# A change to a kernel

A Trainium2 kernel in raw Bass. Each change is traced through the code before it is run; then its result is given, and at the end why.

## The inputs

From the reference program:

~~~python
kernel_name = 'mk_decoder_postln_d2_seqx_r8_5cd9e2'
~~~

The reference program's inputs, by name, type and shape:

~~~text
x: float32 [32, 64, 128]
ctx_1024: float32 [32, 64, 128]
L0_attn_ln1_g: float32 [128]
L0_attn_ln1_b: float32 [128]
L0_attn_ln2_g: float32 [128]
L0_attn_ln2_b: float32 [128]
L0_attn_W1: float32 [128, 512]
L0_attn_b1: float32 [512]
L0_attn_W2: float32 [512, 128]
L0_attn_b2: float32 [128]
L0_xattn_Wq: float32 [128, 128]
L0_xattn_bq: float32 [128]
L0_xattn_Wk: float32 [128, 128]
L0_xattn_bk: float32 [128]
L0_xattn_Wv: float32 [128, 128]
L0_xattn_bv: float32 [128]
L0_xattn_Wo: float32 [128, 128]
L0_xattn_bo: float32 [128]
L0_ffn_wg: float32 [128, 8]
L0_ffn_w1: float32 [8, 128, 512]
L0_ffn_b1: float32 [8, 512]
L0_ffn_w2: float32 [8, 512, 128]
L0_ffn_b2: float32 [8, 128]
L1_attn_W_write: float32 [128, 128]
L1_attn_W_read: float32 [128, 128]
L1_attn_decay: float32 []
L1_attn_log_alpha: float32 []
L1_xattn_w: float32 [128]
L1_xattn_u: float32 [128]
L1_ffn_attention_mask: float32 [4, 1, 512, 512]
L1_ffn_position_ids: int32 [4, 512]
L1_ffn_router_w: float32 [128, 1]
L1_ffn_router_b: float32 [1]
L1_ffn_wq: float32 [128, 128]
L1_ffn_wk: float32 [128, 128]
L1_ffn_wv: float32 [128, 128]
L1_ffn_wo: float32 [128, 128]
L1_ffn_w1: float32 [128, 512]
L1_ffn_w2: float32 [512, 128]
L1_ffn_ln1: float32 [128]
L1_ffn_ln2: float32 [128]
~~~

## The kernel

This version passes the check below. Parts that the changes do not touch are left out, as marked.

~~~python
from contextlib import ExitStack
import numpy as np
import concourse.bass as bass
from concourse import mybir
F32 = mybir.dt.float32
BF16 = mybir.dt.bfloat16
I32 = mybir.dt.int32
ALU = mybir.AluOpType
ACT = mybir.ActivationFunctionType
AX = mybir.AxisListType.X
B, S, D = 32, 64, 128
T = B * S
P = 128
NT = T // P
NQ = NT // 4
H, HD = 16, 8
F = 512
FC = F // P
E, TOPK = 8, 2
CAP = TOPK * ((T + E - 1) // E)
LN_EPS = 1e-5
RMS_EPS = 1e-6
NEG = -1e30
KEEP = int(0.125 * S)
NSEL = KEEP - 1
BPS = P // KEEP
NS = B // BPS
BT = NT // NS
VW = 2 * (HD + 1)
def constants():
# ... lines 31 to 36 left out
    W = 16
    ok = (k[None] <= pos[:, None]) & (k[None] >= pos[:, None] - (W - 1)) & (k[None] <= 2 * pos[:, None] - (W - 1))
    c["window"] = np.where(ok, 0.0, NEG)
    npad = np.where(pos < W - 1, np.minimum(pos + 1, W - 1 - pos), 0)
# ... lines 41 to 48 left out
    same = seq[:, None] == seq[None, :]
    c["same_seq"] = same
    c["same_seq_before"] = same & (p[None, :] < p[:, None])
    c["row_index"] = np.tile(p[None, :], (P, 1))
    c["decay_steps"] = np.maximum(p[None, :] - 1 - p[:, None], 0)
    c["causal"] = same & (p[None, :] > p[:, None]) & (pos[:, None] > 0)
    c["steps"] = np.tile(np.maximum(k - 1.0, 0.0)[None], (P, 8))
    c["carry"] = np.tile((k > 0)[None], (P, 8))
    c["first_choice"] = np.tile(E - np.arange(E)[None], (P, 1))
    c["expert_base"] = np.tile((CAP * np.arange(E))[None], (P, 1))
    c["spare"] = E * CAP + P * np.arange(TOPK * NT)[None] + p[:, None]
    c["slot_base"] = KEEP * ((2 * np.arange(NT)[None] + seq[:, None]) % BPS) + 1
    sp, sk = p % 64, k
    c["slot_block"] = np.where((sp[:, None] // KEEP == sk[None] // KEEP) & (sk[None] % KEEP < NSEL), 0.0, NEG)
    c["inv_freq"] = np.tile((1.0 / np.float32(10000.0) ** (np.arange(0, HD, 2, dtype=np.float32) / np.float32(HD)))[None], (P, 1))
    c["scan_carry"] = np.tile((np.arange(2 * NT) > 0)[None], (P, E))
    at, cols = {}, []
    n = 0
    for name, a in c.items():
        a = np.asarray(a, np.float32)
        at[name] = (n, a.shape[1])
        n += a.shape[1]
        cols.append(a)
    return at, np.ascontiguousarray(np.concatenate(cols, 1))
CONST_AT, CONST = constants()
def build(nc, io):
    with ExitStack() as ctx:
        def sb(name, shape, dt=F32):
            return ctx.enter_context(nc.sbuf_tensor(name, [P] + shape, dt))
        def sem(name):
            return ctx.enter_context(nc.semaphore(name))
        x_tok = sb("x_tok", [NT, D])
        x_side = sb("x_side", [NT, D])
        work = sb("work", [NT, D])
# ... lines 83 to 85 left out
        q_diag = sb("q_diag", [NT, 2, P])
        k_comp = sb("k_comp", [NT, 2, S])
        v_pair = sb("v_pair", [B, H // 2, VW])
# ... lines 89 to 97 left out
        stats = sb("stats", [NT, 6])
        mv = sb("mv", [NT, 2])
# ... lines 100 to 102 left out
        con = sb("con", [CONST.shape[1]])
        ident_bf = sb("ident_bf", [P], BF16)
        mask_bf = sb("mask_bf", [2, S], BF16)
        rows = sb("rows", [8, D])
# ... lines 107 to 110 left out
        wk = sb("wk", [D])
        wv = sb("wv", [D])
        wo = sb("wo", [D])
        wg = sb("wg", [E])
        mw1 = sb("mw1", [E, F])
        mw2 = sb("mw2", [E, FC, D])
        mb1 = sb("mb1", [E, FC])
        mb2 = sb("mb2", [E, D])
        hT = sb("hT", [2, FC, 512])
        hT_flat = hT[:, :, :, :].rearrange("p a f n -> p (a f n)")
        wcomb = sb("wcomb", [4 * P])
        decay = sb("decay", [P])
        seq_mask = sb("seq_mask", [3, P])
        pos_i = sb("pos_i", [NT], I32)
        w_pos = sb("w_pos", [2, NT])
        fqkv = sb("fqkv", [3 * D])
        wqkv = sb("wqkv", [3 * D])
        fwo = sb("fwo", [D])
        fw1 = sb("fw1", [F])
# ... lines 130 to 138 left out
        ROUTE = {"onehot": 0, "logits": 256, "eq": 384, "gate": 512, "tot": 640, "run": 896, "at": 1152, "m0": 1408,
                 "m1": 1424, "c": 1440, "e": 1456, "gt": 1472, "tie": 1488, "ge": 1504}
        place = sb("place", [2, TOPK * NT], I32)
        expert_in = nc.dram_tensor("expert_in", (E * CAP + TOPK * T, D), F32, kind="Internal").ap()
        expert_out = nc.dram_tensor("expert_out", (E * CAP, D), F32, kind="Internal").ap()
        def expert_x(e):
            return q_diag[:, 2 * e:2 * e + 2].rearrange("p t g n -> p (t g) n")
        def expert_y(e):
            return probsT[:, e % 2, 0:512].rearrange("p (t d) -> p t d", d=D)
        def fetched(k, t):
            return x_side[:, t] if k == 0 else k_comp[:, t].rearrange("p g s -> p (g s)")
        def route(name, n):
            return routing[:, ROUTE[name]:ROUTE[name] + n]
        def sel(t):
            return mw1[:, t // 4, (t % 4) * P:(t % 4 + 1) * P]
        def selT(t):
            return mw1[:, 4 + t // 4, (t % 4) * P:(t % 4 + 1) * P]
        def rope_z(g, which, half):
            at = 3072 + g * 512 + which * 256 + half * P
            return hT_flat[:, at:at + P]
        def scrap(i):
            return probsT[:, :, :].rearrange("p a n -> p (a n)")[:, i * P:(i + 1) * P]
        def seqs(ap):
            return ap.rearrange("p (b s) -> p b s", s=S)
        def rec_b(q, i):
            return hT[:, q % 2, i]
        def con_at(name):
            a, n = CONST_AT[name]
            return con[:, a:a + n]
        ident = con_at("ident")
        COL = {"bq": 0, "bk": 2, "b1": 4, "u": 8, "w": 9, "ln1": 10, "ln2": 11, "router": 12, "decay": 13,
               "log_alpha": 14, "router_b": 15, "half_alpha": 16, "log_gamma": 17, "ed": 18, "eg": 19, "t": 20, "t2": 21, "t3": 22}
        def col(name, n=1):
            return cols[:, COL[name]:COL[name] + n]
        bank = ctx.enter_context(nc.psum_tensor("bank", [P, 8, 512], F32))
        s_con = sem("s_con")
        s_x = sem("s_x")
        s_attn_in = sem("s_attn_in")
        s_w = sem("s_w")
        s_w2 = sem("s_w2")
        s_out = sem("s_out")
        s_setup = sem("s_setup")
        stage_end = sem("stage_end")
        s_dve = sem("s_dve")
        s_pool = sem("s_pool")
        s_act = sem("s_act")
        s_pe = sem("s_pe")
        def names(stage, *what):
            return {n: sem(f"{stage}_{n}") for n in what}
        class Chain:
            def __init__(self, eng, s):
                self.eng, self.s, self.n = eng, s, 0
            def mark(self, ins):
                self.n += 1
                ins.then_inc(self.s, 1)
                return self.n
            def wait(self, n):
                self.eng.wait_ge(self.s, n)
            def __call__(self, ins):
                self.wait(self.mark(ins))
        def end_stage(eng, n):
            eng.drain().then_inc(stage_end, 1)
            eng.wait_ge(stage_end, 4 * n)
        ATT = ("spread", "scores", "shifted", "exp", "transposed", "evacuated", "weighted", "taken", "seeded", "max", "pad")
        att = {s: names(s, *(ATT if s == "cross" else ATT[:-2])) for s in ("self", "cross", "slots")}
        LNS = ("stats", "rstd", "y", "yT", "yT_out")
        norm_sems = names("norm", *LNS)
        ln = {s: {**norm_sems, "tiles": NT * i, "quads": NQ * i}
              for i, s in enumerate(("ln1", "ln3", "ln4", "ln5", "ln6", "ln7", "ln8"))}
# ... lines 208 to 218 left out
        s_lin = names("lin", "w", "w_sb", "consts", "one_plus", "scores", "masked", "v", "v_sb", "read", "taken")
        s_rec = names("rec", "ready", "rates", "exp", "ekv", "sum", "tok", "taken")
        s_sel = names("sel", "weights", "wcol", "rows", "ranked", "sel", "half", "half_sb", "gathered", "turned", "selT", "back")
        s_slot = names("slot", "squares", "rms", "hn", "pe", "act", "angle", "trig", "rope", "keys", "values")
        block = ctx.enter_context(nc.Block())
        def head_view(ap):
            return ap.rearrange("p (h k) -> p h k", k=S)
        def o_view(i):
            return bank[:, 6 + i % 2, 0:H * (HD + 1)].rearrange("p (h e) -> p h e", e=HD + 1)
        def att_spread(pool, s, n):
            hm = con_at("head_of_row")[:, None, :, None].to_broadcast([P, 2, 8, S])
            for i in range(n):
                if i >= 2:
                    pool.wait_ge(s["scores"], i - 1)
                nc.gpsimd.tensor_tensor(k_heads[:, i % 2], k_comp[:, i, :, None, :].to_broadcast([P, 2, 8, S]),
                                        hm, ALU.mult).then_inc(s["spread"], 1)
        def att_pe(pe, s, n, mask_lhs, mask_of, seed):
            def scores(i):
                pe.wait_ge(s["spread"], i + 1)
                seeded = seed and i >= 2
                if seeded:
                    pe.wait_ge(s["seeded"], i - 1)
                for g in (0, 1):
                    out = bank[:, 2 * (i % 2) + g, :]
                    last = nc.tensor.matmul(out, q_diag[:, i, g], k_heads[:, i % 2, g].rearrange("p h k -> p (h k)"),
                                            start=not seeded, stop=seeded, skip_group_check=seeded)
                    if not seeded:
                        last = nc.tensor.matmul(out, mask_lhs, mask_of(i), start=False, stop=True)
                last.then_inc(s["scores"], 1)
            def turn(i):
                pe.wait_ge(s["exp"], i + 1)
                if i >= 1:
                    pe.wait_ge(s["evacuated"], i)
                for hp in range(H // 2):
                    last = nc.tensor.transpose(bank[:, 4 + hp // 4, (hp % 4) * P:(hp % 4 + 1) * P],
                                               probs[:, i % 2, hp * P:(hp + 1) * P], ident)
                last.then_inc(s["transposed"], 1)
            def weigh(i):
                pe.wait_ge(s["evacuated"], i + 1)
                if i >= 2:
                    pe.wait_ge(s["taken"], i - 1)
                for b in (0, 1):
                    for hp in range(H // 2):
                        at = hp * P + b * S
                        last = nc.tensor.matmul(bank[b * S:(b + 1) * S, 6 + i % 2, hp * VW:(hp + 1) * VW],
                                                probsT[:, i % 2, at:at + S], v_pair[:, 2 * i + b, hp],
                                                start=True, stop=True)
                last.then_inc(s["weighted"], 1)
            for i in range(n + 2):
                if i < n:
                    scores(i)
                if 1 <= i <= n:
                    turn(i - 1)
                if i >= 2:
                    weigh(i - 2)
        def att_act(act, s, n, pad, mask):
            def put_mask(i):
                act.wait_ge(s["shifted"], i - 1)
                nc.scalar.copy(bank[:, 2 * (i % 2):2 * (i % 2) + 2, :].rearrange("p a (h k) -> p (a h) k", k=S),
                               mask[:, None, :].to_broadcast([P, H, S])).then_inc(s["seeded"], 1)
            def evac(i):
                act.wait_ge(s["transposed"], i + 1)
                if i >= 2:
                    act.wait_ge(s["weighted"], i - 1)
                nc.scalar.copy(probsT[:, i % 2], bank[:, 4:6, :].rearrange("p a n -> p (a n)")).then_inc(s["evacuated"], 1)
            for i in range(n):
                if i >= 1:
                    evac(i - 1)
                if 1 <= i < n - 1:
                    put_mask(i + 1)
                if pad:
                    act.wait_ge(s["max"], i + 1)
                    if i >= 4:
                        act.wait_ge(s["taken"], i - 3)
                    nc.scalar.activation(pad_exp[:, i % 4], neg_max0[:, i % 4], ACT.Exp).then_inc(s["pad"], 1)
                act.wait_ge(s["shifted"], i + 1)
                nc.scalar.activation(probs[:, i % 2], probs[:, i % 2], ACT.Exp).then_inc(s["exp"], 1)
            evac(n - 1)
        def att_dve(dve, s, n, pad, link):
            def step(i, j):
                if i is not None:
                    m, capped = neg_max[:, i % 2], neg_cap[:, i % 2]
                    sc = bank[:, 2 * (i % 2):2 * (i % 2) + 2, :].rearrange("p a (h k) -> p (a h) k", k=S)
                    dve.wait_ge(s["scores"], i + 1)
                    have_m = link.mark(nc.vector.tensor_reduce(m, sc, AX, ALU.max, negate=True))
                if j is not None:
                    d, r = denom[:, j % 2], r_denom[:, j % 2]
                    sums = o_view(j)[:, :, HD]
                    dve.wait_ge(s["weighted"], j + 1)
                    if pad:
                        dve.wait_ge(s["pad"], j + 1)
                        have_d = link.mark(nc.vector.scalar_tensor_tensor(
                            d, pad_exp[:, j % 4], con_at("npad"), sums, ALU.mult, ALU.add))
                    else:
                        have_r = link.mark(nc.vector.reciprocal(r, sums))
                if i is not None:
                    link.wait(have_m)
                    if pad:
                        if i >= 4:
                            dve.wait_ge(s["pad"], i - 3)
                        nc.vector.tensor_scalar(neg_max0[:, i % 4], m, 0.0, None, ALU.min).then_inc(s["max"], 1)
                        have_m = link.mark(nc.vector.tensor_scalar(capped, m, con_at("pad_ceiling"), None, ALU.min))
                        m = capped
                if j is not None and pad:
                    link.wait(have_d)
                    have_r = link.mark(nc.vector.reciprocal(r, d))
                if i is not None:
                    link.wait(have_m)
                    if i >= 2:
                        dve.wait_ge(s["transposed"], i - 1)
                    nc.vector.tensor_tensor(head_view(probs[:, i % 2]), sc, m[:, :, None].to_broadcast([P, H, S]),
                                            ALU.add).then_inc(s["shifted"], 1)
                if j is not None:
                    link.wait(have_r)
                    nc.vector.tensor_tensor(work[:, j].rearrange("p (h d) -> p h d", d=HD), o_view(j)[:, :, 0:HD],
                                            r[:, :, None].to_broadcast([P, H, HD]), ALU.mult).then_inc(s["taken"], 1)
            for i in range(n + 3):
                step(i if i < n else None, i - 3 if i >= 3 else None)
        def ln_stats(s, t):
            def f(link):
                link(nc.vector.bn_stats(stats[:, t], work[:, t]))
                nc.vector.bn_aggr(mv[:, t], stats[:, t]).then_inc(s["stats"], 1)
            return f
        def ln_apply(dve, s, t, out):
            dve.wait_ge(s["rstd"], s["quads"] + t // 4 + 1)
            return nc.vector.tensor_scalar(out, work[:, t], mv[:, t, 0:1], rstd[:, t:t + 1], ALU.subtract, ALU.mult)
        def ln_dve(dve, s, link, head, tail, lag=8):
            summed, told = {}, {}
            for t in range(NT + lag):
                if t < NT:
                    summed[t] = link.mark(head(t))
                if 1 <= t <= NT:
                    link.wait(summed[t - 1])
                    told[t - 1] = link.mark(nc.vector.bn_stats(stats[:, t - 1], work[:, t - 1]))
                if 2 <= t <= NT + 1:
                    link.wait(told[t - 2])
                    nc.vector.bn_aggr(mv[:, t - 2], stats[:, t - 2]).then_inc(s["stats"], 1)
                if t >= lag:
                    tail(t - lag)
        def rstd_of(pool, s, q, link, eps=LN_EPS):
            t = 4 * q
            pool.wait_ge(s["stats"], s["tiles"] + t + 4)
            link(nc.gpsimd.tensor_scalar(var_e[:, t:t + 4], mv[:, t:t + 4, 1], eps, None, ALU.add))
            nc.gpsimd.tensor_tensor(rstd[:, t:t + 4], var_e[:, t:t + 4], neg_half[:, t:t + 4], ALU.pow).then_inc(s["rstd"], 1)
        def ln_pool(pool, s, link, eps=LN_EPS):
            for q in range(NQ):
                rstd_of(pool, s, q, link, eps)
        def ln_pe(pe, s, quad, src):
            bk = 6 + quad % 2
            if s["quads"] + quad >= 2:
                pe.wait_ge(s["yT_out"], s["quads"] + quad - 1)
            for j in range(4):
                t = 4 * quad + j
                pe.wait_ge(s["y"], s["tiles"] + t + 1)
                last = nc.tensor.transpose(bank[:, bk, j * P:(j + 1) * P], src[:, t], ident)
            last.then_inc(s["yT"], 1)
        def ln_act(act, s, quad):
            act.wait_ge(s["yT"], s["quads"] + quad + 1)
            nc.scalar.copy(xT[:, quad * 512:(quad + 1) * 512], bank[:, 6 + quad % 2, :]).then_inc(s["yT_out"], 1)
        LOADS = ((rows[:, :, :], "rows"), (cols[:, 0:16], "cols"), (aw1[:, :], "L0_attn_W1"),
                 (aw2[:, :, :], "L0_attn_W2"), (wq[:, :], "wq"), (wk[:, :], "wk"), (wv[:, :], "wv"),
                 (wo[:, :], "wo"), (wg[:, :], "L0_ffn_wg"), (ctxT[:, :], "ctxT"), (mw1[:, :, :], "mw1"),
                 (mw2[:, :, :, :], "mw2"), (mb1[:, :, :], "mb1"), (mb2[:, :, :], "mb2"),
                 (wcomb[:, 0:2 * P], "w_read_write"), (seq_mask[:, :, :], "seq_mask"), (pos_i[:, :], "pos"),
                 (fqkv[:, :], "fqkv"), (fwo[:, :], "L1_ffn_wo"), (fw1[:, :], "L1_ffn_w1"), (fw2[:, :, :], "fw2"))
        N_W = len(LOADS)
        @block.sync
        def _(sp):
            sp.dma_start(con[:, :], io["const"]).then_inc(s_con, 16)
            sp.dma_start(k_comp[:, :, :, :], io["k_self"]).then_inc(s_attn_in, 16)
            sp.dma_start(q_diag[:, :, :, :], io["q_self"]).then_inc(s_attn_in, 16)
            sp.dma_start(v_pair[:, :, :, :], io["v_self"]).then_inc(s_attn_in, 16)
            sp.dma_start(x_tok[:, :, :], io["x"]).then_inc(s_x, 16)
            for dst, src in LOADS:
                sp.dma_start(dst, io[src]).then_inc(s_w, 16)
            sp.wait_ge(s_setup, 3)
            sp.dma_start(expert_in[0:E * CAP, :].rearrange("(n p) d -> p n d", p=P),
                         hT[:, 0, 0, None, 0:D].to_broadcast([P, E * CAP // P, D])).then_inc(s_moe["zeroed"], 16)
            sp.wait_ge(s_w, 16 * N_W)
            sp.wait_ge(s_x, 16)
            sp.wait_ge(s_moe["zeroed"], 16)
            sp.wait_ge(s_moe["placed"], 16 * TOPK * NT)
            for e in range(E):
                sp.dma_start(expert_x(e), expert_in[e * CAP:(e + 1) * CAP, :].rearrange("(n p) d -> p n d", p=P))                    .then_inc(s_moe_in[e], 16)
            for e in range(E):
                sp.wait_ge(s_moe["out"], e + 1)
                sp.dma_start(expert_out[e * CAP:(e + 1) * CAP, :].rearrange("(n p) d -> p n d", p=P), expert_y(e))                    .then_inc(s_moe_st[e % 2], 16)
            for q in range(NQ):
                sp.wait_ge(ln["ln8"]["y"], ln["ln8"]["tiles"] + 4 * q + 4)
                sp.dma_start(io["out"][:, 4 * q:4 * q + 4], x_tok[:, 4 * q:4 * q + 4]).then_inc(s_out, 16)
            sp.wait_ge(s_out, 16 * NQ)
            sp.wait_ge(stage_end, 4)
        @block.gpsimd
        def _(pool):
            link = Chain(pool, s_pool)
            tt, ts = nc.gpsimd.tensor_tensor, nc.gpsimd.tensor_scalar
            link(nc.gpsimd.memset(neg_half[:, :], -0.5))
            link(nc.gpsimd.memset(hT[:, 0, 0, 0:D], 0.0))
            nc.gpsimd.memset(xT0[:, 0:1], 0.0).then_inc(s_setup, 1)
            pool.wait_ge(s_con, 16)
            pool.wait_ge(s_attn_in, 48)
            att_spread(pool, att["self"], NT)
            ln_pool(pool, ln["ln1"], link)
            for q in range(NQ):
                side = x_side[:, 4 * q:4 * q + 4]
                pool.wait_ge(ln["ln1"]["yT"], q + 1)
                tt(side, side, rows[:, 4:5].to_broadcast([P, 4, D]), ALU.add).then_inc(s_side, 1)
            for q in range(NQ + 1):
                if q < NQ:
                    rstd_of(pool, ln["ln2"], q, link)
                if q >= 1:
                    rstd_of(pool, ln["ln3"], q - 1, link)
# ... lines 431 to 438 left out
            for j in range(TOPK * NT):
                nc.gpsimd.indirect_dma_start(
                    out=expert_in[:, :], out_offset=bass.IndirectOffsetOnAxis(ap=place[:, 0, j:j + 1], axis=0),
                    in_=x_tok[:, j % NT], in_offset=None).then_inc(s_moe["placed"], 16)
            pool.wait_ge(s_moe["placed"], 16 * TOPK * NT)
            for b in (0, 1):
                pool.wait_ge(s_moe_st[b], 16 * (E // 2))
            for t in range(NT):
                if t >= 4:
                    pool.wait_ge(ln["ln5"]["stats"], ln["ln5"]["tiles"] + t - 3)
                for k in (0, 1):
                    nc.gpsimd.indirect_dma_start(
# ... lines 451 to 456 left out
            for q in range(NQ):
                if q >= 2:
                    pool.wait_ge(s_rec["sum"], q - 1)
                pool.wait_ge(s_rec["exp"], q + 1)
                tt(seqs(rec_b(q, 1))[:, :, 2:S], seqs(rec_b(q, 0))[:, :, 1:S - 1],
# ... lines 462 to 465 left out
            def rms(n):
                pool.wait_ge(s_slot["squares"], n)
                link(ts(slot_s[:, 2:4], slot_s[:, 0:2], 1.0 / D, RMS_EPS, ALU.mult, ALU.add))
                tt(slot_s[:, 4:6], slot_s[:, 2:4], neg_half[:, 0:2], ALU.pow).then_inc(s_slot["rms"], 1)
# ... lines 470 to 472 left out
            rms(2)
            ln_pool(pool, ln["ln8"], link)
            end_stage(pool, 1)
        @block.tensor
        def _(pe):
            mm, tr = nc.tensor.matmul, nc.tensor.transpose
            def cols4(bk, j, n=P):
                return bank[:, bk, j * n:(j + 1) * n]
            pe.wait_ge(s_con, 16)
            pe.wait_ge(s_attn_in, 48)
            pe.wait_ge(s_setup, 3)
            mb = lambda j: (lambda i: mask_bf[:, j, None, :].to_broadcast([P, 8, S]))
            att_pe(pe, att["self"], NT, ident_bf[:, :], mb(0), True)
            pe.wait_ge(att["self"]["taken"], NT)
            pe.wait_ge(s_w, 16 * N_W)
            for q in range(NQ + 1):
                if q < NQ:
                    ln_pe(pe, ln["ln1"], q, x_side)
                    pe.wait_ge(ln["ln1"]["yT_out"], q + 1)
                    for f in range(FC):
                        if q >= 1:
                            pe.wait_ge(s_hT, FC * (q - 1) + f + 1)
# ... lines 495 to 532 left out
            for q in range(NQ + 4):
                if q < NQ:
                    if q >= 2:
                        pe.wait_ge(s_oTs, q - 1)
                    pe.wait_ge(att["cross"]["taken"], 4 * q + 4)
                    for j in range(4):
                        last = tr(cols4(q % 2, j), work[:, 4 * q + j], ident)
                    last.then_inc(s_oT, 1)
                if 1 <= q <= NQ:
                    u = q - 1
                    pe.wait_ge(s_oTs, u + 1)
                    if u >= 2:
                        pe.wait_ge(ln["ln4"]["stats"], ln["ln4"]["tiles"] + 4 * (u - 1))
                    for j in range(4):
                        mm(cols4(2 + u % 2, j), probsT[:, u % 2, j * P:(j + 1) * P], wo[:, :], start=True, stop=True)\
# ... lines 548 to 557 left out
            oh = route("onehot", 2 * NT * E)
            mm(bank[:, 0, 0:256], con_at("earlier_row"), oh, start=True, stop=True).then_inc(s_r["ranks"], 1)
            mm(bank[:, 1, 0:256], con_at("ones"), oh, start=True, stop=True).then_inc(s_r["ranks"], 1)
            tr(bank[:, 3, 0:P], wcomb[:, P:2 * P], ident).then_inc(s_lin["w"], 1)
            pe.wait_ge(s_lin["w_sb"], 1)
            mm(bank[:, 2, 0:P], wcomb[:, 0:P], wcomb[:, 2 * P:3 * P], start=True, stop=True).then_inc(s_lin["w"], 1)
            pe.wait_ge(s_lin["w_sb"], 2)
            def turn_in(e):
                pe.wait_ge(s_moe_in[e], 16)
                if e >= 2:
                    pe.wait_ge(s_moe["xT"], e - 1)
                for j in range(4):
                    last = tr(cols4(6 + e % 2, j), expert_x(e)[:, j], ident)
                last.then_inc(s_moe["turned"], 1)
            turn_in(0)
            for e in range(E + 1):
                if e < E:
                    pe.wait_ge(s_moe["xT"], e + 1)
                    for f in range(FC):
                        if e >= 1:
                            pe.wait_ge(s_mhT, FC * (e - 1) + f + 1)
                        mm(bank[:, f], mw1[:, e, f * P:(f + 1) * P], probs[:, e % 2, 0:512], start=True, stop=True)                            .then_inc(s_mh, 1)
                if e + 1 < E:
                    turn_in(e + 1)
# ... lines 582 to 726 left out
        def _(act):
# ... lines 728 to 732 left out
            for q in range(NQ):
# ... lines 734 to 736 left out
                for f in range(FC):
                    act.wait_ge(s_h, FC * q + f + 1)
                    A(hT[:, q % 2, f], bank[:, f], ACT.Relu, bias=cols[:, COL["b1"] + f:COL["b1"] + f + 1]).then_inc(s_hT, 1)
            for q in range(NQ):
                ln_act(act, ln["ln3"], q)
# ... lines 742 to 749 left out
            for q in range(NQ):
                if q < NQ:
                    act.wait_ge(s_oT, q + 1)
                    if q >= 2:
                        act.wait_ge(s_wo, 4 * (q - 1))
                    cp(probsT[:, q % 2, 0:512], bank[:, q % 2]).then_inc(s_oTs, 1)
            for q in range(NQ):
                ln_act(act, ln["ln4"], q)
# ... lines 758 to 765 left out
            act.wait_ge(s_lin["w"], 1)
            cp(wcomb[:, 2 * P:3 * P], bank[:, 3, 0:P]).then_inc(s_lin["w_sb"], 1)
            act.wait_ge(s_lin["w"], 2)
            cp(wcomb[:, 3 * P:4 * P], bank[:, 2, 0:P]).then_inc(s_lin["w_sb"], 1)
            def input_out(e):
                act.wait_ge(s_moe["turned"], e + 1)
                if e >= 2:
                    act.wait_ge(s_mh, FC * (e - 1))
                cp(probs[:, e % 2, 0:512], bank[:, 6 + e % 2]).then_inc(s_moe["xT"], 1)
            input_out(0)
            for e in range(E):
                if e >= 2:
                    act.wait_ge(s_mo, e - 1)
                for f in range(FC):
                    act.wait_ge(s_mh, FC * e + f + 1)
                    A(hT[:, e % 2, f], bank[:, f], ACT.Relu, bias=mb1[:, e, f:f + 1]).then_inc(s_mhT, 1)
                if e + 1 < E:
                    input_out(e + 1)
            for q in range(NQ):
                ln_act(act, ln["ln5"], q)
            for q in range(NQ + 2):
                if q < NQ:
                    act.wait_ge(s_lin["v"], q + 1)
                    if q >= 2:
                        act.wait_ge(s_lin["read"], 4 * (q - 1))
                    cp(probsT[:, q % 2, 0:512], bank[:, 2 + q % 2]).then_inc(s_lin["v_sb"], 1)
                if q >= 2:
                    ln_act(act, ln["ln6"], q - 2)
# ... lines 794 to 796 left out
            for q in range(NQ + 1):
                if q < NQ:
                    k = xT[:, q * 512:(q + 1) * 512]
                    act.wait_ge(ln["ln6"]["yT_out"], ln["ln6"]["quads"] + q + 1)
                    if q >= 2:
                        act.wait_ge(s_rec["sum"], q - 1)
                    A(rec_b(q, 0), k, ACT.Exp)
                    A(seqs(rec_b(q, 2))[:, :, 2:S], seqs(k)[:, :, 1:S - 1], ACT.Exp, scale=-1.0)
                    A(rec_b(q, 3), k, ACT.Exp, bias=col("u")).then_inc(s_rec["exp"], 1)
                if q >= 1:
                    u = q - 1
                    act.wait_ge(s_rec["tok"], u + 1)
                    cp(work[:, 4 * u:4 * u + 4].rearrange("p t d -> p (t d)"), bank[:, u % 2]).then_inc(s_rec["taken"], 1)
            for q in range(NQ):
                ln_act(act, ln["ln7"], q)
            for q in range(NQ):
                act.wait_ge(s_sel["half"], q + 1)
                if q >= 2:
                    act.wait_ge(s_sel["half"], q + 1)
                cp(probs[:, q % 2, 0:512], bank[:, 5 + q % 2]).then_inc(s_sel["half_sb"], 1)
            for q in range(NQ):
                act.wait_ge(s_sel["turned"], q + 1)
                cp(mw1[:, 4 + q, :], bank[:, (0, 1, 2, 0)[q]]).then_inc(s_sel["selT"], 1)
            act.wait_ge(s_slot["angle"], 1)
            A(slot_trig[:, :, :, :], slot_angle[:, :, :, :], ACT.Sin).then_inc(s_slot["trig"], 1)
            act.wait_ge(s_slot["pe"], 1)
            cp(hT_flat[:, 256:512], bank[:, 0, 0:256]).then_inc(s_slot["act"], 1)
            act.wait_ge(s_slot["pe"], 2)
            cp(hT_flat[:, 512:768].rearrange("p (g n) -> p g n", g=NS), bank[:, 1:3, 2 * D:3 * D]).then_inc(s_slot["act"], 1)
            act.wait_ge(s_slot["pe"], 3)
            cp(q_diag[:, 0:NS].rearrange("p t g n -> p (t g n)"), bank[:, 3])
            cp(k_comp[:, 0:NS].rearrange("p t g n -> p (t g n)"), bank[:, 4, 0:256]).then_inc(s_slot["keys"], 1)
            att_act(act, att["slots"], NS, False, None)
            act.wait_ge(s_slot["pe"], 4)
            cp(hT_flat[:, 0:256], bank[:, 7, 0:256]).then_inc(s_slot["act"], 1)
            act.wait_ge(s_slot["pe"], 6)
            cp(hT_flat[:, 256:512], bank[:, 0, 0:256]).then_inc(s_slot["act"], 1)
            act.wait_ge(s_slot["pe"], 7)
            A(hT_flat[:, 1024:2048], bank[:, 1:3, :].rearrange("p a n -> p (a n)"), ACT.Gelu_apprx_tanh).then_inc(s_slot["act"], 1)
            end_stage(act, 1)
        @block.vector
        def _(dve):
            link = Chain(dve, s_dve)
            tt, ts, stt, cp = nc.vector.tensor_tensor, nc.vector.tensor_scalar, nc.vector.scalar_tensor_tensor, nc.vector.tensor_copy
            dve.wait_ge(s_con, 16)
            cp(ident_bf[:, :], ident).then_inc(s_setup, 1)
            a = CONST_AT["band"][0]
            cp(mask_bf[:, :, :].rearrange("p a n -> p (a n)"), con[:, a:a + 2 * S]).then_inc(s_setup, 1)
            att_dve(dve, att["self"], NT, False, link)
            dve.wait_ge(s_x, 16)
            dve.wait_ge(s_w, 16 * N_W)
            s = ln["ln1"]
            def head(t):
                return tt(work[:, t], work[:, t], x_tok[:, t], ALU.add)
            def tail(t):
                link(ln_apply(dve, s, t, x_side[:, t]))
                link(tt(x_side[:, t], x_side[:, t], rows[:, 0], ALU.mult))
                tt(x_side[:, t], x_side[:, t], rows[:, 1], ALU.add).then_inc(s["y"], 1)
            ln_dve(dve, s, link, head, tail)
            for t in range(NT + 12):
                if t < NT:
                    dve.wait_ge(s_side, t // 4 + 1)
                    dve.wait_ge(s_o, t + 1 if t < 0 else 4 * (t // 4) + 4)
                    x = tt(work[:, t], bank[:, 4 + (t // 4) % 2, (t % 4) * P:(t % 4 + 1) * P], x_side[:, t], ALU.add)
                    x.then_inc(s_o_free, 1)
                    dve.wait_ge(s_o_free, t + 1)
                    ln_stats(ln["ln2"], t)(link)
                if 6 <= t < NT + 6:
# ... lines 865 to 870 left out
                if t >= 12:
                    ln_apply(dve, ln["ln3"], t - 12, x_tok[:, t - 12]).then_inc(ln["ln3"]["y"], 1)
            for q in range(NQ):
                b0 = 3 * (q % 2)
# ... lines 875 to 887 left out
            s = ln["ln4"]
            def head(t):
                dve.wait_ge(s_wo, 4 * (t // 4) + 4)
                dve.wait_ge(s_side, NQ + t // 4 + 1)
                return tt(work[:, t], bank[:, 2 + (t // 4) % 2, (t % 4) * P:(t % 4 + 1) * P], x_side[:, t], ALU.add)
            def tail(t):
                ln_apply(dve, ln["ln4"], t, x_tok[:, t]).then_inc(ln["ln4"]["y"], 1)
            ln_dve(dve, s, link, head, tail)
            def v3(name):
                return route(name, NT * E).rearrange("p (t e) -> p t e", e=E)
            def over_e(ap):
                return ap[:, :, None].to_broadcast([P, NT, E])
# ... lines 900 to 940 left out
            link(tt(slot, slot, con_at("spare"), ALU.add))
            cp(place[:, 0], slot).then_inc(s_r["slots"], 1)
            dve.wait_ge(s_lin["consts"], 1)
            link(ts(col("half_alpha"), col("t3"), 0.5, None, ALU.mult))
# ... lines 945 to 948 left out
            for e in range(E):
# ... lines 950 to 952 left out
                tt(expert_y(e), bank[:, 4 + e % 2].rearrange("p (t d) -> p t d", d=D),
                   mb2[:, e:e + 1].to_broadcast([P, 4, D]), ALU.add).then_inc(s_moe["out"], 1)
            def head(t):
                dve.wait_ge(s_fetch[t % 4], 32 * (t // 4 + 1))
                link(stt(work[:, t], fetched(0, t), route("m0", NT)[:, t:t + 1], x_tok[:, t], ALU.mult, ALU.add))
                return stt(work[:, t], fetched(1, t), route("m1", NT)[:, t:t + 1], work[:, t], ALU.mult, ALU.add)
            def tail(t):
                ln_apply(dve, s, t, x_tok[:, t]).then_inc(s["y"], 1)
            ln_dve(dve, s, link, head, tail)
            s = ln["ln6"]
# ... lines 963 to 988 left out
            for q in range(NQ + 2):
# ... lines 990 to 1003 left out
                if 1 <= q <= NQ:
                    dve.wait_ge(s_rec["taken"], q)
                    for t in range(4 * q - 4, 4 * q):
                        ln_stats(s, t)(link)
                if q >= 2:
                    for t in range(4 * q - 8, 4 * q - 4):
                        ln_apply(dve, s, t, x_tok[:, t]).then_inc(s["y"], 1)
            cp(w_pos[:, 1], pos_i[:, :])
            dve.wait_ge(s_sel["weights"], 1)
# ... lines 1013 to 1015 left out
            for t in range(NT):
                dve.wait_ge(s_sel["rows"], t // 4 + 1)
                if t >= 5:
                    dve.wait_ge(s_sel["ranked"], t - 4)
# ... lines 1020 to 1039 left out
            def squares_of(src):
                for g in range(NS):
                    last = stt(scrap(g + 4 * (src is slot_x)), src[:, g], 1.0, src[:, g], ALU.mult, ALU.mult,
                               accum_out=slot_s[:, g:g + 1])
                last.then_inc(s_slot["squares"], 1)
            def scaled(src, n):
                dve.wait_ge(s_slot["rms"], n)
                for g in range(NS):
                    last = ts(hT_flat[:, g * P:(g + 1) * P], src[:, g], slot_s[:, 4 + g:5 + g], None, ALU.mult)
                last.then_inc(s_slot["hn"], 1)
# ... lines 1050 to 1099 left out
            s = ln["ln8"]
            def head(t):
                dve.wait_ge(s_sel["back"], t // 4 + 1)
                return stt(work[:, t], x_tok[:, t], ge[:, t:t + 1], bank[:, 4 + t // 4, (t % 4) * P:(t % 4 + 1) * P], ALU.mult, ALU.add)
            def tail(t):
                ln_apply(dve, s, t, x_tok[:, t]).then_inc(s["y"], 1)
            ln_dve(dve, s, link, head, tail)
            end_stage(dve, 1)
def lay_out(i):
    f = lambda n: np.asarray(i[n])
    x, c = f("x"), f("ctx_1024")
    a = {"const": CONST}
    a["x"] = x.reshape(NT, P, D).transpose(1, 0, 2)
    xr = x.reshape(NT, 2, S, 2, 64).transpose(1, 4, 0, 3, 2)
    a["k_self"] = xr.reshape(P, NT, 2, S)
    q = np.zeros((2, 64, NT, 2, 2, S), np.float32)
    q[0, :, :, :, 0], q[1, :, :, :, 1] = xr[0], xr[1]
    a["q_self"] = q.reshape(P, NT, 2, P)
    v = np.zeros((2, S, B, H // 2, 2, HD + 1), np.float32)
    xv = x.reshape(B, S, H // 2, 2, HD).transpose(3, 1, 0, 2, 4)
    for h in (0, 1):
        v[h, :, :, :, h, 0:HD] = xv[h]
        v[h, :, :, :, h, HD] = 1.0
    a["v_self"] = v.reshape(P, B, H // 2, VW)
    a["ctxT"] = c.reshape(T, D).T
    a["rows"] = np.tile(np.stack([f(n) for n in ("L0_attn_ln1_g", "L0_attn_ln1_b", "L0_attn_ln2_g", "L0_attn_ln2_b",
                                                 "L0_attn_b2", "L0_xattn_bv", "L0_xattn_bo", "L0_xattn_bo")])[None], (P, 1, 1))
    one = lambda n: np.broadcast_to(f(n).reshape(1, 1), (P, 1))
    two = lambda n: np.tile(f(n).reshape(2, 64).T, (2, 1))
    a["cols"] = np.concatenate([two("L0_xattn_bq"), two("L0_xattn_bk"), f("L0_attn_b1").reshape(FC, P).T,
                                f("L1_xattn_u")[:, None], f("L1_xattn_w")[:, None], f("L1_ffn_ln1")[:, None],
                                f("L1_ffn_ln2")[:, None], f("L1_ffn_router_w"), one("L1_attn_decay"),
                                one("L1_attn_log_alpha"), one("L1_ffn_router_b")], 1)
# ... lines 1133 to 1140 left out
    a["mb2"] = np.tile(f("L0_ffn_b2")[None], (P, 1, 1))
# ... lines 1142 to 1154 left out
def kernel(**inputs):
    import concourse.bacc as bacc
    from concourse.bass_utils import run_bass_kernel_spmd
    nc = bacc.Bacc("TRN2", target_bir_lowering=False, num_devices=1)
    arrays = {f"in_{n}": v for n, v in lay_out(inputs).items()}
    io = {n[3:]: nc.dram_tensor(n, v.shape, mybir.dt.from_np(v.dtype), kind="ExternalInput").ap() for n, v in arrays.items()}
    io["out"] = nc.dram_tensor("out", (P, NT, D), F32, kind="ExternalOutput").ap()
    build(nc, io)
    r = run_bass_kernel_spmd(nc, [arrays], core_ids=[0])
    return np.ascontiguousarray(np.asarray(r.results[0]["out"]).transpose(1, 0, 2)).reshape(B, S, D)
~~~

## The check

Each version is built for the chip and then run in the instruction-level simulator with its race detector on. The run must end, and the outputs must be finite and agree with the reference within bounds. A version can fail by a data race, a semaphore race, a deadlock, NaN or inf, wrong values, a read of memory that it has not written, or a refusal by the build. The simulator fills memory that was never written with NaN and refuses most reads of bytes that still belong to an earlier tile.

## Change 1, to the kernel above

~~~diff
--- before.py
+++ after.py
@@ -64,7 +64,9 @@
     c["scan_carry"] = np.tile((np.arange(2 * NT) > 0)[None], (P, E))
     at, cols = {}, []
     n = 0
-    for name, a in c.items():
+    first = ("ident", "band", "window", "npad", "pad_ceiling", "head_of_row")
+    for name in [*first, *(n for n in c if n not in first)]:
+        a = c[name]
         a = np.asarray(a, np.float32)
         at[name] = (n, a.shape[1])
         n += a.shape[1]
@@ -117,6 +119,7 @@
         mb1 = sb("mb1", [E, FC])
         mb2 = sb("mb2", [E, D])
         hT = sb("hT", [2, FC, 512])
+        v_rows = hT[:, 1].rearrange("p f n -> p (f n)")
         hT_flat = hT[:, :, :, :].rearrange("p a f n -> p (a f n)")
         wcomb = sb("wcomb", [4 * P])
         decay = sb("decay", [P])
@@ -173,7 +176,9 @@
         bank = ctx.enter_context(nc.psum_tensor("bank", [P, 8, 512], F32))
         s_con = sem("s_con")
         s_x = sem("s_x")
-        s_attn_in = sem("s_attn_in")
+        s_k_in = [sem(f"keys_in{q}") for q in range(NQ)]
+        s_v_in = [sem(f"values_in{q}") for q in range(NQ)]
+        s_built, s_v_clear, s_normed = sem("s_built"), sem("s_v_clear"), sem("s_normed")
         s_w = sem("s_w")
         s_w2 = sem("s_w2")
         s_out = sem("s_out")
@@ -225,15 +230,21 @@
             return ap.rearrange("p (h k) -> p h k", k=S)
         def o_view(i):
             return bank[:, 6 + i % 2, 0:H * (HD + 1)].rearrange("p (h e) -> p h e", e=HD + 1)
-        def att_spread(pool, s, n):
+        def att_spread(pool, s, n, before=None, after=None):
             hm = con_at("head_of_row")[:, None, :, None].to_broadcast([P, 2, 8, S])
             for i in range(n):
+                if before:
+                    before(i)
                 if i >= 2:
                     pool.wait_ge(s["scores"], i - 1)
                 nc.gpsimd.tensor_tensor(k_heads[:, i % 2], k_comp[:, i, :, None, :].to_broadcast([P, 2, 8, S]),
                                         hm, ALU.mult).then_inc(s["spread"], 1)
-        def att_pe(pe, s, n, mask_lhs, mask_of, seed):
+                if after:
+                    after(i)
+        def att_pe(pe, s, n, mask_lhs, mask_of, seed, have_q=None, have_v=None):
             def scores(i):
+                if have_q:
+                    have_q(i)
                 pe.wait_ge(s["spread"], i + 1)
                 seeded = seed and i >= 2
                 if seeded:
@@ -254,6 +265,8 @@
                                                probs[:, i % 2, hp * P:(hp + 1) * P], ident)
                 last.then_inc(s["transposed"], 1)
             def weigh(i):
+                if have_v:
+                    have_v(i)
                 pe.wait_ge(s["evacuated"], i + 1)
                 if i >= 2:
                     pe.wait_ge(s["taken"], i - 1)
@@ -284,8 +297,6 @@
             for i in range(n):
                 if i >= 1:
                     evac(i - 1)
-                if 1 <= i < n - 1:
-                    put_mask(i + 1)
                 if pad:
                     act.wait_ge(s["max"], i + 1)
                     if i >= 4:
@@ -293,8 +304,10 @@
                     nc.scalar.activation(pad_exp[:, i % 4], neg_max0[:, i % 4], ACT.Exp).then_inc(s["pad"], 1)
                 act.wait_ge(s["shifted"], i + 1)
                 nc.scalar.activation(probs[:, i % 2], probs[:, i % 2], ACT.Exp).then_inc(s["exp"], 1)
+                if i + 2 < n:
+                    put_mask(i + 2)
             evac(n - 1)
-        def att_dve(dve, s, n, pad, link):
+        def att_dve(dve, s, n, pad, link, also=None):
             def step(i, j):
                 if i is not None:
                     m, capped = neg_max[:, i % 2], neg_cap[:, i % 2]
@@ -311,6 +324,8 @@
                             d, pad_exp[:, j % 4], con_at("npad"), sums, ALU.mult, ALU.add))
                     else:
                         have_r = link.mark(nc.vector.reciprocal(r, sums))
+                if also:
+                    also(i if i is not None else j + 3)
                 if i is not None:
                     link.wait(have_m)
                     if pad:
@@ -381,14 +396,16 @@
                  (mw2[:, :, :, :], "mw2"), (mb1[:, :, :], "mb1"), (mb2[:, :, :], "mb2"),
                  (wcomb[:, 0:2 * P], "w_read_write"), (seq_mask[:, :, :], "seq_mask"), (pos_i[:, :], "pos"),
                  (fqkv[:, :], "fqkv"), (fwo[:, :], "L1_ffn_wo"), (fw1[:, :], "L1_ffn_w1"), (fw2[:, :, :], "fw2"))
-        N_W = len(LOADS)
+        N_W = len(LOADS) + 1
+        CON_FIRST = sum(CONST_AT["head_of_row"])
         @block.sync
         def _(sp):
-            sp.dma_start(con[:, :], io["const"]).then_inc(s_con, 16)
-            sp.dma_start(k_comp[:, :, :, :], io["k_self"]).then_inc(s_attn_in, 16)
-            sp.dma_start(q_diag[:, :, :, :], io["q_self"]).then_inc(s_attn_in, 16)
-            sp.dma_start(v_pair[:, :, :, :], io["v_self"]).then_inc(s_attn_in, 16)
+            sp.dma_start(con[:, 0:CON_FIRST], io["const"][:, 0:CON_FIRST]).then_inc(s_con, 16)
+            for q in range(NQ):
+                sp.dma_start(k_comp[:, 4 * q:4 * q + 4], io["k_self"][:, 4 * q:4 * q + 4]).then_inc(s_k_in[q], 16)
+                sp.dma_start(v_rows[:, 512 * q:512 * (q + 1)], io["v_self"][:, 512 * q:512 * (q + 1)]).then_inc(s_v_in[q], 16)
             sp.dma_start(x_tok[:, :, :], io["x"]).then_inc(s_x, 16)
+            sp.dma_start(con[:, CON_FIRST:], io["const"][:, CON_FIRST:]).then_inc(s_w, 16)
             for dst, src in LOADS:
                 sp.dma_start(dst, io[src]).then_inc(s_w, 16)
             sp.wait_ge(s_setup, 3)
@@ -415,10 +432,30 @@
             link(nc.gpsimd.memset(neg_half[:, :], -0.5))
             link(nc.gpsimd.memset(hT[:, 0, 0, 0:D], 0.0))
             nc.gpsimd.memset(xT0[:, 0:1], 0.0).then_inc(s_setup, 1)
+            nc.gpsimd.memset(v_pair[:, :, :, :], 0.0).then_inc(s_v_clear, 1)
+            pool.wait_ge(s_v_clear, 1)
+            for h in (0, 1):
+                nc.gpsimd.memset(v_pair[64 * h:64 * h + 64, :, :, h * (HD + 1) + HD], 1.0).then_inc(s_v_clear, 1)
+                pool.wait_ge(s_v_clear, 2 + h)
             pool.wait_ge(s_con, 16)
-            pool.wait_ge(s_attn_in, 48)
-            att_spread(pool, att["self"], NT)
-            ln_pool(pool, ln["ln1"], link)
+            def keys_here(i):
+                if i % 4 == 0:
+                    pool.wait_ge(s_k_in[i // 4], 16)
+            def gain(q):
+                side = x_side[:, 4 * q:4 * q + 4]
+                pool.wait_ge(s_normed, 4 * q + 4)
+                link(tt(side, side, rows[:, 0:1].to_broadcast([P, 4, D]), ALU.mult))
+                tt(side, side, rows[:, 1:2].to_broadcast([P, 4, D]), ALU.add).then_inc(ln["ln1"]["y"], 4)
+            def norm1(i):
+                if i == 8:
+                    pool.wait_ge(s_w, 16 * N_W)
+                if i % 4 == 3 and 0 <= (i - 11) // 4 < NQ:
+                    rstd_of(pool, ln["ln1"], (i - 11) // 4, link)
+                if i % 4 == 0 and 0 <= (i - 16) // 4 < NQ:
+                    gain((i - 16) // 4)
+            att_spread(pool, att["self"], NT, keys_here, norm1)
+            for i in range(NT, 2 * NT):
+                norm1(i)
             for q in range(NQ):
                 side = x_side[:, 4 * q:4 * q + 4]
                 pool.wait_ge(ln["ln1"]["yT"], q + 1)
@@ -479,10 +516,10 @@
             def cols4(bk, j, n=P):
                 return bank[:, bk, j * n:(j + 1) * n]
             pe.wait_ge(s_con, 16)
-            pe.wait_ge(s_attn_in, 48)
             pe.wait_ge(s_setup, 3)
             mb = lambda j: (lambda i: mask_bf[:, j, None, :].to_broadcast([P, 8, S]))
-            att_pe(pe, att["self"], NT, ident_bf[:, :], mb(0), True)
+            att_pe(pe, att["self"], NT, ident_bf[:, :], mb(0), True,
+                   lambda i: pe.wait_ge(s_built, 2 * (i // 4) + 1), lambda i: pe.wait_ge(s_built, 2 * (i // 4) + 2))
             pe.wait_ge(att["self"]["taken"], NT)
             pe.wait_ge(s_w, 16 * N_W)
             for q in range(NQ + 1):
@@ -842,17 +879,46 @@
             cp(ident_bf[:, :], ident).then_inc(s_setup, 1)
             a = CONST_AT["band"][0]
             cp(mask_bf[:, :, :].rearrange("p a n -> p (a n)"), con[:, a:a + 2 * S]).then_inc(s_setup, 1)
-            att_dve(dve, att["self"], NT, False, link)
-            dve.wait_ge(s_x, 16)
+            link(nc.vector.memset(q_diag[:, :, :, :], 0.0))
+            dve.wait_ge(s_v_clear, 3)
+            def build_quad(q):
+                dve.wait_ge(s_k_in[q], 16)
+                for b in (0, 1):
+                    r = slice(64 * b, 64 * b + 64)
+                    last = cp(q_diag[r, 4 * q:4 * q + 4, :, 64 * b:64 * b + 64], k_comp[r, 4 * q:4 * q + 4])
+                last.then_inc(s_built, 1)
+                dve.wait_ge(s_v_in[q], 16)
+                for h in (0, 1):
+                    r = slice(64 * h, 64 * h + 64)
+                    last = cp(v_pair[r, 8 * q:8 * q + 8, :, h * (HD + 1):h * (HD + 1) + HD],
+                              v_rows[r, 512 * q:512 * (q + 1)].rearrange("p (b a e) -> p b a e", a=H // 2, e=HD))
+                last.then_inc(s_built, 1)
+            s1, summed, told = ln["ln1"], {}, {}
+            def norm1(i):
+                if i % 4 == 1 and i // 4 + 1 < NQ:
+                    build_quad(i // 4 + 1)
+                if i == 4:
+                    dve.wait_ge(s_x, 16)
+                t = i - 4
+                if 0 <= t < NT:
+                    dve.wait_ge(att["self"]["taken"], t + 1)
+                    summed[t] = link.mark(tt(work[:, t], work[:, t], x_tok[:, t], ALU.add))
+                t = i - 5
+                if 0 <= t < NT:
+                    link.wait(summed[t])
+                    told[t] = link.mark(nc.vector.bn_stats(stats[:, t], work[:, t]))
+                t = i - 6
+                if 0 <= t < NT:
+                    link.wait(told[t])
+                    nc.vector.bn_aggr(mv[:, t], stats[:, t]).then_inc(s1["stats"], 1)
+                t = i - 11
+                if 0 <= t < NT:
+                    ln_apply(dve, s1, t, x_side[:, t]).then_inc(s_normed, 1)
+            build_quad(0)
+            att_dve(dve, att["self"], NT, False, link, norm1)
+            for i in range(NT + 3, NT + 11):
+                norm1(i)
             dve.wait_ge(s_w, 16 * N_W)
-            s = ln["ln1"]
-            def head(t):
-                return tt(work[:, t], work[:, t], x_tok[:, t], ALU.add)
-            def tail(t):
-                link(ln_apply(dve, s, t, x_side[:, t]))
-                link(tt(x_side[:, t], x_side[:, t], rows[:, 0], ALU.mult))
-                tt(x_side[:, t], x_side[:, t], rows[:, 1], ALU.add).then_inc(s["y"], 1)
-            ln_dve(dve, s, link, head, tail)
             for t in range(NT + 12):
                 if t < NT:
                     dve.wait_ge(s_side, t // 4 + 1)
@@ -1112,15 +1178,7 @@
     a["x"] = x.reshape(NT, P, D).transpose(1, 0, 2)
     xr = x.reshape(NT, 2, S, 2, 64).transpose(1, 4, 0, 3, 2)
     a["k_self"] = xr.reshape(P, NT, 2, S)
-    q = np.zeros((2, 64, NT, 2, 2, S), np.float32)
-    q[0, :, :, :, 0], q[1, :, :, :, 1] = xr[0], xr[1]
-    a["q_self"] = q.reshape(P, NT, 2, P)
-    v = np.zeros((2, S, B, H // 2, 2, HD + 1), np.float32)
-    xv = x.reshape(B, S, H // 2, 2, HD).transpose(3, 1, 0, 2, 4)
-    for h in (0, 1):
-        v[h, :, :, :, h, 0:HD] = xv[h]
-        v[h, :, :, :, h, HD] = 1.0
-    a["v_self"] = v.reshape(P, B, H // 2, VW)
+    a["v_self"] = x.reshape(B, S, H // 2, 2, HD).transpose(3, 1, 0, 2, 4).reshape(P, B * (H // 2) * HD)
     a["ctxT"] = c.reshape(T, D).T
     a["rows"] = np.tile(np.stack([f(n) for n in ("L0_attn_ln1_g", "L0_attn_ln1_b", "L0_attn_ln2_g", "L0_attn_ln2_b",
                                                  "L0_attn_b2", "L0_xattn_bv", "L0_xattn_bo", "L0_xattn_bo")])[None], (P, 1, 1))
~~~

### Trace

1. Hunks in order.
 - constants(): six names go first in `con`.
 - `v_rows` aliases `hT[:, 1]`.
 - `s_attn_in` gives way to four `s_k_in`, four `s_v_in`, `s_built`, `s_v_clear` and `s_normed`.
 - `att_spread`, `att_pe` and `att_dve` gain hooks.
 - `att_act` moves `put_mask` behind the exp (banks 0 to 3, `seeded`).
 - `N_W` grows by 1; `con` arrives in two DMAs.
 - sync loads `k_comp` and `v_rows` in quads.
 - Pool clears `v_pair`, writes its ones, and runs ln1's rstd and gain.
 - PE waits on `s_built`.
 - Vector builds `q_diag` and `v_pair` and runs ln1 inside the attention.
 - lay_out drops `q_self` and packs `v_self`.

2. Constants. Does `con[:, a:a + 2 * S]` still hold band then window? `first` puts "band" directly before "window". `sum(CONST_AT["head_of_row"])` is offset plus width, so the first DMA ends exactly after that block. Pool's `head_of_row`, PE's `ident` and the masks all lie inside it. The rest counts in `s_w`: 16 per load, one more load, and every printed wait is for `16 * N_W`, so no partial count is used. Printed readers of later columns come after such a wait on PE, Pool or Vector. Some constants are left out, but the six names match names the printed code uses.

3. Shapes. H//2 = 8, NT = 16, NQ = 4, VW = 18. `v_self` has 32·8·8 = 2048 columns, as does `hT[:, 1]` (4·512). A quad is 512 columns, 8 batches × 8 pairs × 8 elements, copied to `v_pair[r, 8q:8q+8, :, 9h:9h+8]`, also 8×8×8. Row 64h+s holds half h in both layouts, and the ones go to column 9h+8, as the old host code did. For q, partitions 64b to 64b+63 take columns 64b to 64b+63 from `k_comp`; the old `q[0, ..., 0]`, `q[1, ..., 1]` gave the same. Each copy has one SBUF input starting at the output's partition 0 or 64, and fp32 throughout, so operands are legal.

4. Who writes `v_pair` first? Pool memsets it and waits `s_v_clear` 1, writes ones for h=0 and waits 2, for h=1 and waits 3. Vector has `dve.wait_ge(s_v_clear, 3)` before `build_quad(0)`. The Trainium skill's GPSIMD page warns that consecutive Pool instructions do not hold the cores together; here each is followed by a semaphore wait. `q_diag` is cleared under `link`, which waits for completion before the copies.

5. `s_built` counts: quad q gives 2q+1 after q_diag and 2q+2 after v_pair. Only the second copy of each pair increments. The first precedes it on Vector, whose queue the Trainium skill's tensor-engine page calls strict FIFO, with a drain between ops on the vector page. PE scores(0) needs 1, scores(4) needs 3, scores(12) needs 7; weigh(12) needs 8. Vector builds quad 1 at step 1, quad 2 at step 5, quad 3 at step 9. Could Vector wait for PE while PE waits for a later quad? Step 9 waits for scores(9), which needs quad 2, built at step 5. No cycle. `s_k_in` and `s_v_in` have one DMA each and sync issues all of them before any wait.

6. When is `hT[:, 1]` overwritten? ACT writes it as `hT[:, q % 2, f]` at q=1 after `s_h`. PE produces that after weigh(15), which waited `s_built` 8. The early Pool memset touches only `hT[:, 0, 0]`. Reuse is therefore ordered.

7. `put_mask`. It now runs k = i+2 for i = 0..13, so k = 2..15, the same set as before (i = 1..14, k = i+1). It waits `shifted` k−1 = i+1, which ACT just waited on. Scores(k) waits `seeded` k−1: the first gives 1 for k=2, the last 14 for k=15. The bank pair belongs to tile i, whose last reader is the shift. Tile i+1 uses the other pair. ACT's evac(i−1) waits for turn(i−1), which follows scores(i), needing put_mask(i), issued at trip i−2. That is earlier, so no cycle arises. For slots, NS = 2 and `i + 2 < 2` never holds, so the None mask is unused.

8. Vector's ln1. The hook is called with 0..15, then j+3 = 16, 17, 18; the tail loop runs 19..26. The add handles t = i−4 and waits `taken` i−3. At step 4 that is 1, issued at the end of step 3; at step 18 it is 15, issued at step 17; at 19 it is 16, issued at 18. bn_stats follows at i−5 after `summed`, bn_aggr at i−6 after `told`, apply at i−11, ending with t=15 at 26. `x_tok` is covered by `s_x` at i=4. Extra `link` marks fall between `have_m` and its wait, but the wait is for a lower number in one in-order stream, so it cannot be met without that reduction.

9. Pool against Vector, as a possible cycle. rstd runs at i = 11, 15, 19, 23; gain at 16, 20, 24, 28.
 - Pool 11: spread(11) needs scores count 10, then rstd(0) needs `stats` 4, given by Vector at i=9. Vector at 11 applies t=0 and needs `rstd` 1.
 - Pool 15: rstd(1) needs `stats` 8, Vector i=13. Vector first needs it at 15.
 - Pool 16: gain(0) needs `s_normed` 4, Vector i=14, which uses only rstd 1.
 - Pool 19: `stats` 12 at Vector i=17; Vector 19 needs rstd 3. Pool 20 needs `s_normed` 8, Vector 18.
 - Pool 23: `stats` 16 at Vector 21; Vector 23 needs rstd 4. Pool 28 needs `s_normed` 16, Vector 26.
 Each requirement precedes its consumer, so nothing circles. Pool's `s_w` wait at i=8 depends only on loads issued without a wait.

10. The gain. `rows` is read after that `s_w` wait. The multiply is linked, the add reads its result, and the y increment follows it. Values equal the old (work−mean)·rstd·rows0+rows1. Later, Pool adds `rows[:, 4:5]` to the same tile after `yT` q+1; PE raised that after waiting y and reading the tile, so both hazards are closed.

11. `then_inc(ln["ln1"]["y"], 4)`. Is 4 allowed on a compute instruction? The Trainium skill's overview says compute semaphores increment by 1, which reads as a usage rule beside DMA's 16; no printed line or tool message shows the builder refusing 4. This remains a risk rather than a found refusal. The arithmetic fits: PE waits t+1 with values 4, 8, 12, 16, and ln3 starts from `tiles` 16. `y` now has two incrementers, Pool in ln1 and Vector in ln3. Could they mix? Vector's ln3 y needs ln3's rstd, which Pool issues after waiting `yT` 4, and PE raised that after waiting y 16. They are ordered.

12. Reuse after ln1. ln2's bn_aggr overwrites `mv` and Pool's ln2 overwrites `rstd`. Vector waits `s_side`, which comes after all Pool reads of `mv`; Pool has waited `s_normed` 16, after all Vector reads of ln1's `rstd`. The removed `s = ln["ln1"]` has no printed reader before `s = ln["ln4"]`; lines 865 to 870 are left out. No printed wait on `s_attn_in` survives, and the PE and Pool readers it covered have new waits.

13. Weighing. No certain fault appears: counts, aliases, layouts and the Pool–Vector interleaving all agree. The riskiest new access is Pool's in-place gain on `x_side` while Vector still normalises later tiles. It is closed by `pool.wait_ge(s_normed, 4 * q + 4)`. The increment of 4 and the left-out lines hold the residual doubt. The forecast is a pass.

Verdict before the run: it passes the check (chance of passing: 86 in 100).

### Result

The version passed the check.

## Why change 1 passed

A near version failed with a data race:

~~~text
RaceCondition: Serialization hazard (Pool instruction with Q7 core 0 writing SBUF partitions 64-79 then Pool instruction with Q7 core 4 writing SBUF partitions 64-79): the earlier instruction is Pool instruction #10 and engine Pool is only synchronized with Pool instructions through #8 when the current instruction issues; two Q7 cores both reading, or both writing, the same 16 SBUF partitions at the same time can corrupt data and hang the Pool engine (seen on trn2 hardware). Make the Pool engine wait for the earlier instruction's completion before it issues the current one.
Earlier instruction:
[cut]
~~~

From that version to this one:

~~~diff
--- before.py
+++ after.py
@@ -437,4 +437,5 @@
             for h in (0, 1):
                 nc.gpsimd.memset(v_pair[64 * h:64 * h + 64, :, :, h * (HD + 1) + HD], 1.0).then_inc(s_v_clear, 1)
+                pool.wait_ge(s_v_clear, 2 + h)
             pool.wait_ge(s_con, 16)
             def keys_here(i):
~~~

The likeliest place to break is the one-writing on Pool. `nc.gpsimd.memset(v_pair[64 * h:64 * h + 64, ...], 1.0)` with h = 1 starts at partition 64. Pool's Q7 cores are counted from the operand's start, so core 0 writes partitions 64-79 there. The next Pool compute instruction is the first spread into `k_heads[:, i % 2]`; it starts at partition 0, so its core 4 writes the same partitions. The two touch different bytes, yet the hazard is two cores on one group of 16 partitions.

`pool.wait_ge(s_v_clear, 2 + h)` keeps this right: at h = 1 it waits for 3, the count after the clear and both one-memsets. The waits on `s_con` and `s_k_in` that follow say nothing about Pool's own completion.

The near version lacks only that line. Its message names core 0, then core 4, on partitions 64-79, with Pool synchronized through #8 and the earlier instruction #10. That likely makes #8 the clear, covered by `pool.wait_ge(s_v_clear, 1)`, #10 the h = 1 memset, and the later one the first spread; the message cuts off the pair. The deciding rule comes from the message; the GPSIMD page states that consecutive Pool instructions are no barrier between cores, and warns of stale reads across cores, not of two cores writing the same partitions. The kernel before the change had no Pool write starting at partition 64 here.

The trace in hindsight. The forecast was right. Step 4 came nearest: it cited the page's warning and closed it with waits for 1, 2 and 3, but took the hazard as order within `v_pair`. It never named the h = 1 memset against the first spread, nor the cores counted from partition 64, and step 13 ranked the `x_side` gain as riskiest instead. The recounts of `s_built`, `seeded`, `taken`, `stats` and `s_normed` hold. The pass settles step 11's doubt for the build and simulator: an increment of 4 on a compute instruction is accepted; on a chip it was not run. It also shows that the left-out constants of step 2 and the left-out lines of step 12 break nothing in this check.

To carry over. When a change adds a Pool instruction on a partition slice that does not start at 0, check for a completion wait or an explicit drain between it and each other Pool instruction that reaches the same 16 partitions from another start, both reading or both writing, even if the buffers differ.
